# A change to a kernel

A Trainium2 kernel in Tile for eight cores. Each change is traced through the code before it is run; then its result is given, and at the end why.

## The inputs

From the reference program:

~~~python
kernel_name = 'mk_decoder_postln_d1_seqx_r4_bb1e98'
~~~

The reference program's inputs, by name, type and shape, before any split over the cores:

~~~text
x: bfloat16 [4, 1024, 256]
ctx_1024: bfloat16 [4, 77, 256]
L0_attn_Wq: bfloat16 [256, 256]
L0_attn_bq: bfloat16 [256]
L0_attn_Wk: bfloat16 [256, 256]
L0_attn_bk: bfloat16 [256]
L0_attn_Wv: bfloat16 [256, 256]
L0_attn_bv: bfloat16 [256]
L0_attn_Wo: bfloat16 [256, 256]
L0_attn_bo: bfloat16 [256]
L0_attn_layerscale: bfloat16 [256]
L0_xattn_wq_w: bfloat16 [256, 256]
L0_xattn_wq_b: bfloat16 [256]
L0_xattn_wk_w: bfloat16 [256, 256]
L0_xattn_wk_b: bfloat16 [256]
L0_xattn_wv_w: bfloat16 [256, 256]
L0_xattn_wv_b: bfloat16 [256]
L0_xattn_dense_w: bfloat16 [256, 256]
L0_xattn_dense_b: bfloat16 [256]
L0_ffn_W_r: bfloat16 [256, 256]
L0_ffn_W_k: bfloat16 [256, 256]
L0_ffn_W_v: bfloat16 [256, 256]
L0_ffn_mu_r: bfloat16 [256]
L0_ffn_mu_k: bfloat16 [256]
~~~

## The kernel

This version passes the check below.

~~~python
import math
import ml_dtypes
import numpy as np
import concourse.bass as bass
import concourse.tile as tile
from concourse import mybir
from concourse.kernels.custom_comms.operand import DstId, remote_transfer
from concourse.libnrt import PhysicalAddress, get_dma_mask_from_physical, logical_to_physical_core_id
BF = mybir.dt.bfloat16
F32 = mybir.dt.float32
I32 = mybir.dt.int32
AF = mybir.ActivationFunctionType
OP = mybir.AluOpType
ET = mybir.EngineType
AX = mybir.AxisListType.X
VECS = ["L0_attn_bq", "L0_attn_bk", "L0_attn_bv", "L0_attn_bo", "L0_attn_layerscale",
        "L0_xattn_wq_b", "L0_xattn_wk_b", "L0_xattn_wv_b", "L0_xattn_dense_b",
        "L0_ffn_mu_r", "L0_ffn_mu_k"]
MATS = ["L0_attn_Wk", "L0_attn_Wo", "L0_attn_Wv", "L0_attn_Wq",
        "L0_xattn_wk_w", "L0_xattn_wv_w", "L0_xattn_wq_w", "L0_xattn_dense_w",
        "L0_ffn_W_r", "L0_ffn_W_k", "L0_ffn_W_v"]
NK = 77
CH = 128
NCH = 5
ROWS = 8 * NK
HB = [0, 1, 3, 4, 5]
EPS = 1e-5
LOGIT_LIMIT = 76.0
ORDER = None
def input_shard_spec():
    return {"x": (("core_a", "core_b"), None, None),
            "ctx_1024": (("core_a", "core_b"), None, None)}
def _tables():
    bf = ml_dtypes.bfloat16
    ident = np.eye(128, dtype=np.float32)
    hm = np.zeros((128, 8), np.float32)
    for e in range(128):
        hm[e, e // 16] = 1
    rm = np.zeros((128, 2, NCH, 3), np.float32)
    for c in range(NCH):
        for p in range(CH):
            r = c * CH + p
            if r < ROWS:
                rm[p, :, c, r // NK - HB[c]] = 1
    tab = np.concatenate([ident, hm, rm.reshape(128, -1)], 1).astype(bf)
    sel = np.zeros((8, 8), np.float32)
    for r in range(1, 8, 2):
        sel[r, r - 1] = 1
    hind = np.zeros((32, 2, NCH * CH), np.float32)
    for h in range(16):
        hind[h, h // 8, (h % 8) * NK:(h % 8 + 1) * NK] = 1
        hind[16 + h] = hind[h]
    return tab, sel.astype(bf), hind.reshape(32, -1).astype(bf)
class Program:
    def __init__(self):
        self.steps = []
    def add(self, kind, fn):
        self.steps.append((kind, fn))
    def engine(self, kind, eng):
        prog = self
        class Recorder:
            def __getattr__(self, name):
                def call(*a, **k):
                    prog.add(kind, lambda: getattr(eng, name)(*a, **k))
                return call
        return Recorder()
    def issue(self, order):
        for i in order or range(len(self.steps)):
            self.steps[i][1]()
def kernel(tc: tile.TileContext, ins: dict, outs: list) -> None:
    nc = tc.nc
    x, ctxd, out = ins["x"], ins["ctx_1024"], outs[0]
    tab_np, sel_np, hind_np = _tables()
    tab_d = nc.inline_tensor(tab_np, name="ktab")
    sel_d = nc.inline_tensor(sel_np, name="ksel")
    hind_d = nc.inline_tensor(hind_np, name="khind")
    NT = tab_np.shape[1]
    prog = Program()
    V, S, G_ = prog.engine("V", nc.vector), prog.engine("S", nc.scalar), prog.engine("G", nc.gpsimd)
    SP = prog.engine("SP", nc.sync)
    mmr = nc.tensor.matmul
    with tc.sbuf_pool(name="sb", bufs=1) as sb, tc.psum_pool(name="ps", bufs=1) as pp:
        banks = [pp.tile([128, 512], F32, name=f"bank{i}") for i in range(8)]
        uniq = [0]
        def T(shape, dt=BF, name="t"):
            uniq[0] += 1
            return sb.tile(shape, dt, name=f"{name}_{uniq[0]}")
        def pe(*mms):
            def go():
                for o, l, r, st, sp in mms:
                    mmr(o, l, r, start=st, stop=sp)
            prog.add("P", go)
        halfp = nc.tensor.partition_id() % 2
        ones = T([128, 512], BF, "ones")
        V.memset(ones[:], 1.0)
        lnS = T([128, 1], F32, "lnS")
        V.memset(lnS[:], -math.log(1024.0))
        warm = T([128, 1], F32, "warm")
        S.activation(warm[:], lnS[:], AF.Sigmoid)
        mhalf = T([128, 8], F32, "mhalf")
        V.memset(mhalf[:], -0.5)
        tab = T([128, NT], BF, "tab")
        xn = T([128, 8, 256], BF, "xn")
        xv = x[0].rearrange("(i p) d -> p i d", p=128)
        W = {m: T([128, 2, 256], BF, m) for m in MATS}
        rowsA = T([5, 256], BF, "rowsA")
        rowsB = T([len(VECS) - 5, 256], BF, "rowsB")
        ctxn = T([NK, 256], BF, "ctxn")
        selt = T([128, 8], BF, "selt")
        hind = T([32, 2 * NCH * CH], BF, "hind")
        def loadw(eng, m):
            eng.dma_start(out=W[m][:], in_=ins[m][:, :].rearrange("(c p) d -> p c d", p=128))
        SP.dma_start(out=xn[:, 0:4, :], in_=xv[:, 0:4, :])
        S.dma_start(out=tab[:], in_=tab_d[:, :])
        SP.dma_start(out=xn[:, 4:8, :], in_=xv[:, 4:8, :])
        loadw(S, "L0_attn_Wk")
        SP.dma_start(out=rowsA[1:2, :], in_=ins["L0_attn_bk"][:].unsqueeze(0))
        SP.dma_start(out=rowsA[4:5, :], in_=ins["L0_attn_layerscale"][:].unsqueeze(0))
        loadw(S, "L0_attn_Wq")
        loadw(SP, "L0_attn_Wo")
        loadw(SP, "L0_attn_Wv")
        SP.dma_start(out=ctxn[:], in_=ctxd[0])
        for m in MATS[4:]:
            loadw(SP, m)
        for i, n in enumerate(VECS):
            if n in ("L0_attn_bk", "L0_attn_layerscale"):
                continue
            dst = rowsA[i:i + 1, :] if i < 5 else rowsB[i - 5:i - 4, :]
            G_.dma_start(out=dst, in_=ins[n][:].unsqueeze(0))
        def tables():
            pid = nc.sync.partition_id()
            nc.sync.dma_start(out=selt[:], in_=sel_d[bass.ds(pid, 1), :].partition_broadcast(128))
            nc.sync.dma_start(out=hind[:], in_=hind_d[:, :])
        prog.add("SP", tables)
        ident = tab[:, 0:128]
        hmask = tab[:, 128:136]
        rmask = tab[:, 136:136 + 30]
        def filler(n=1, w=512):
            for _ in range(n):
                pe((banks[7][:, 0:w], ones[:, 0:128], ones[:, 0:w], True, True))
        filler(4)
        cen = T([128, 2, 256], BF, "cen")
        V.memset(cen[:], -1.0 / 256)
        for c in range(2):
            V.tensor_scalar_add(cen[:, c, c * 128:(c + 1) * 128], ident, -1.0 / 256)
        def tmat(src, rhs, k):
            p = banks[k]
            pe(*[(p[:, dc * 256:(dc + 1) * 256], src[:, ec, dc * 128:(dc + 1) * 128], rhs[:, ec, :], ec == 0, ec == 1)
                 for dc in range(2) for ec in range(2)])
            return p
        def tplain(src, k):
            p = banks[k]
            pe(*[(p[:, dc * 256 + ec * 128:dc * 256 + ec * 128 + 128], src[:, ec, dc * 128:(dc + 1) * 128], ident,
                  True, True) for dc in range(2) for ec in range(2)])
            return p
        def wtile(name):
            return T([128, 2, 256], BF, name)
        def f2(t):
            return t[:].rearrange("p c e -> p (c e)")
        xT = T([128, 2, 1024], BF, "xT")
        WkT, WqT = wtile("WkT"), wtile("WqT")
        for b in range(2):
            for dc in range(2):
                p = banks[b * 2 + dc]
                pe(*[(p[:, i * 128:(i + 1) * 128], xn[:, b * 4 + i, dc * 128:(dc + 1) * 128], ident, True, True)
                     for i in range(4)])
                (V.tensor_copy if dc == 0 else S.copy)(xT[:, dc, b * 512:(b + 1) * 512], p[:])
            if b == 0:
                filler(1, 384)
                S.copy(f2(WkT), tmat(W["L0_attn_Wk"], cen, 4)[:])
        cols = T([128, 2, 16], F32, "cols")
        colb = T([128, 2, 16], BF, "colb")
        def mkcols(rows, lo, n, bank):
            cp = banks[bank]
            pe(*[(cp[:, dc * 16:dc * 16 + n], rows[:, dc * 128:dc * 128 + 128], ident[0:n, 0:n], True, True)
                 for dc in range(2)])
            V.tensor_copy(cols[:, :, lo:lo + n], cp[:, 0:32].rearrange("p (c n) -> p c n", c=2)[:, :, 0:n])
            V.tensor_copy(colb[:, :, lo:lo + n], cols[:, :, lo:lo + n])
        mkcols(rowsA, 0, 5, 6)
        bp = banks[6][:, 32:34]
        pe(*[(bp[:, ec:ec + 1], cen[:, c, ec * 128:(ec + 1) * 128], colb[:, c, 1:2], c == 0, c == 1)
             for ec in range(2) for c in range(2)])
        bkc = T([128, 2], F32, "bkc")
        V.tensor_copy(bkc[:], bp[:, 0:2])
        D = wtile("Dm")
        for c in range(2):
            V.tensor_scalar_mul(D[:, c, :], cen[:, c, :], cols[:, c, 4:5])
        WoD, WvoT = wtile("WoD"), wtile("WvoT")
        S.copy(f2(WqT), tmat(W["L0_attn_Wq"], cen, 5)[:])
        S.copy(f2(WoD), tmat(W["L0_attn_Wo"], D, 4)[:])
        kc = T([128, 2, 1024], BF, "kc")
        ksq = T([128, 2, 1024], BF, "ksq")
        def keys(b):
            for ec in range(2):
                p = banks[b * 2 + ec]
                pe(*[(p[:], WkT[:, dc, ec * 128:(ec + 1) * 128], xT[:, dc, b * 512:(b + 1) * 512], dc == 0, dc == 1)
                     for dc in range(2)])
                kk = kc[:, ec, b * 512:(b + 1) * 512]
                if ec == 0:
                    V.tensor_scalar_add(kk, p[:], bkc[:, ec:ec + 1])
                else:
                    S.activation(kk, p[:], AF.Identity, bias=bkc[:, ec:ec + 1])
                V.tensor_tensor(ksq[:, ec, b * 512:(b + 1) * 512], kk, kk, OP.mult)
        keys(0)
        def rsqrt(var, n):
            t = T([128, n], F32, "ve")
            G_.tensor_scalar_add(t[:], var[:], EPS)
            r = T([128, n], F32, "rs")
            G_.tensor_tensor(r[:], t[:], mhalf[:, 0:n], OP.pow)
            return r
        def norm_tile(yb, dsts, evac, bank, off=0):
            var = T([128, 1], F32, "var")
            S.activation(T([128, 256], BF, "junk")[:], yb, AF.Square, scale=1.0 / 16, accum_out=var[:])
            r = rsqrt(var, 1)
            dg = T([128, 128], BF, "dg")
            V.tensor_scalar_mul(dg[:], ident, r[:])
            o = banks[bank][:, off:off + 256]
            pe(*[(o[:, c * 128:(c + 1) * 128], yb[:, c * 128:(c + 1) * 128], dg[:], True, True) for c in range(2)])
            evac(dsts, o[:, 0:256].rearrange("p (c t) -> p c t", c=2))
            return r
        def xq(dc, t):
            return xT[:, dc, bass.ds(halfp * 512 + t * 128, 128)]
        qT = T([128, 2, 512], BF, "qT")
        def query(g, ev, bank, bank2):
            p = banks[bank]
            for j in range(2):
                o = p[:, j * 256:(j + 1) * 256]
                pe(*[(o, xq(dc, g * 2 + j), WqT[:, dc, :], dc == 0, False) for dc in range(2)],
                   *[(o, colb[:, c, 0:1].to_broadcast([128, 128]), cen[:, c, :], False, c == 1) for c in range(2)])
            yb = T([128, 2, 256], BF, "qb")
            ev(yb[:].rearrange("p j e -> p (j e)"), p[:])
            var = T([128, 2], F32, "qvar")
            for j in range(2):
                S.activation(T([128, 256], BF, "junk")[:], yb[:, j, :], AF.Square, scale=1.0 / 16, accum_out=var[:, j:j + 1])
            r = rsqrt(var, 2)
            o = banks[bank2]
            for j in range(2):
                dg = T([128, 128], BF, "dg")
                V.tensor_scalar_mul(dg[:], ident, r[:, j:j + 1])
                pe(*[(o[:, c * 256 + j * 128:c * 256 + (j + 1) * 128], yb[:, j, c * 128:(c + 1) * 128], dg[:], True, True)
                     for c in range(2)])
            ev(qT[:, :, g * 256:(g + 1) * 256], o[:].rearrange("p (c t) -> p c t", c=2))
        query(1, S.copy, 5, 7)
        keys(1)
        V.tensor_copy(f2(WvoT), tmat(W["L0_attn_Wv"], WoD, 4)[:])
        rk = T([128, 8], F32, "rk")
        rk0 = T([128, 8], F32, "rk0")
        for b in range(2):
            rp = banks[6][:, 64 + b * 32:96 + b * 32]
            pe(*[(rp[:, i:i + 1], ksq[:, ec, (b * 4 + i) * 128:(b * 4 + i) * 128 + 128], ones[:, 0:1], ec == 0, ec == 1)
                 for i in range(4) for ec in range(2)])
            V.tensor_scalar_add(rk0[:, b * 4:b * 4 + 4], rp[:, 0:4], 256 * EPS)
            G_.tensor_tensor(rk[:, b * 4:b * 4 + 4], rk0[:, b * 4:b * 4 + 4], mhalf[:, 0:4], OP.pow)
        bp = banks[4]
        pe(*[(bp[:, 0:256], colb[:, c, 2:3].to_broadcast([128, 128]), WoD[:, c, :], c == 0, c == 1) for c in range(2)])
        pe(*[(bp[:, 256:512], colb[:, c, 3:4].to_broadcast([128, 128]), D[:, c, :], c == 0, c == 1) for c in range(2)])
        bvoo = T([128, 512], F32, "bvoo")
        V.tensor_copy(bvoo[:], bp[:])
        bvo, boo = bvoo[:, 0:256], bvoo[:, 256:512]
        v2 = T([128, 8, 256], BF, "v2")
        for i in range(0, 8, 2):
            p = banks[i // 2]
            for u in range(2):
                pe(*[(p[:, u * 256:(u + 1) * 256], xT[:, dc, (i + u) * 128:(i + u + 1) * 128], WvoT[:, dc, :],
                      dc == 0, dc == 1) for dc in range(2)])
            V.tensor_tensor(v2[:, i:i + 2, :], p[:].rearrange("p (u e) -> p u e", u=2),
                            bvo.unsqueeze(1).to_broadcast([128, 2, 256]), OP.add)
        x1T = T([128, 2, 512], BF, "x1T")
        y1, r1, y2, r2, aos = [None] * 4, [None] * 4, [None] * 4, [None] * 4, [None] * 4
        def attention(g):
            at = T([128, 8, 256], BF, "at")
            acc = banks[4 if g else 7]
            for i in range(0, 8, 2):
                p = banks[(0, 1, 6)[i // 2 % 3]]
                for u in range(2):
                    pe(*[(p[:, u * 256:u * 256 + 256], kc[:, ec, (i + u) * 128:(i + u + 1) * 128],
                          qT[:, ec, g * 256:(g + 1) * 256], ec == 0, ec == 1) for ec in range(2)])
                for u in range(2):
                    S.activation(at[:, i + u, :], p[:, u * 256:u * 256 + 256], AF.Sigmoid, bias=lnS[:],
                                 scale=rk[:, i + u:i + u + 1])
                if i == 0:
                    pe(*[(acc[:, j * 256:j * 256 + 256], xq(dc, g * 2 + j), cen[:, dc, :], j + dc == 0, False)
                         for j in range(2) for dc in range(2)])
                for u in range(2):
                    pe(*[(acc[:, j * 256:j * 256 + 256], at[:, i + u, j * 128:(j + 1) * 128], v2[:, i + u, :],
                          False, i + u == 7 and j == 1) for j in range(2)])
            for j in range(2):
                t = g * 2 + j
                y1[t] = T([128, 256], BF, "y1b")
                V.tensor_tensor(y1[t][:], acc[:, j * 256:j * 256 + 256], boo, OP.add)
                r1[t] = norm_tile(y1[t][:], x1T[:, :, t * 128:(t + 1) * 128], V.tensor_copy, 5, j * 256)
        query(0, V.tensor_copy, 5, 7)
        attention(1)
        mkcols(rowsB, 5, 6, 2)
        wkT, wvT, wqT = wtile("wkT"), wtile("wvT"), wtile("wqT")
        V.tensor_copy(f2(wkT), tplain(W["L0_xattn_wk_w"], 3)[:])
        ctxT = T([128, 2, 3, NK], BF, "ctxT")
        p = banks[2]
        pe(*[(p[:, c * 128:c * 128 + NK], ctxn[:, c * 128:(c + 1) * 128], ident[0:NK, 0:NK], True, True)
             for c in range(2)])
        for c in range(2):
            V.tensor_copy(ctxT[:, c, :, :], p[:, c * 128:c * 128 + NK].unsqueeze(1).to_broadcast([128, 3, NK]))
        V.tensor_copy(f2(wqT), tplain(W["L0_xattn_wq_w"], 3)[:])
        p = banks[2]
        pe(*[(p[:, ec * 128:ec * 128 + NK], wkT[:, c, ec * 128:(ec + 1) * 128], ctxT[:, c, 0, :], c == 0, c == 1)
             for ec in range(2) for c in range(2)])
        kT = T([128, 2, NK], BF, "kT")
        Kbd = T([128, 2, NCH * CH], BF, "Kbd")
        G_.memset(Kbd[:, :, ROWS:], 0.0)
        for ec in range(2):
            V.tensor_scalar_add(kT[:, ec, :], p[:, ec * 128:ec * 128 + NK], cols[:, ec, 6:7])
            G_.tensor_tensor(Kbd[:, ec, 0:ROWS].rearrange("p (h k) -> p h k", h=8),
                             kT[:, ec, :].unsqueeze(1).to_broadcast([128, 8, NK]),
                             hmask.unsqueeze(2).to_broadcast([128, 8, NK]), OP.mult)
        q2 = [None, None]
        def xquery(g):
            p = banks[4 if g else 5]
            for hf in range(2):
                pe(*[(p[:, hf * 256:(hf + 1) * 256], wqT[:, dc, hf * 128:(hf + 1) * 128],
                      x1T[:, dc, g * 256:(g + 1) * 256], dc == 0, dc == 1) for dc in range(2)])
            q2[g] = T([128, 2, 256], BF, "q2")
            for hf in range(2):
                V.tensor_scalar_add(q2[g][:, hf, :], p[:, hf * 256:(hf + 1) * 256], cols[:, hf, 5:6])
        p = banks[3]
        pe(*[(p[:, hf * 128:(hf + 1) * 128], wqT[:, c, hf * 128:(hf + 1) * 128], wqT[:, c, hf * 128:(hf + 1) * 128],
              c == 0, c == 1) for hf in range(2) for c in range(2)])
        gram = T([128, 2, 128], BF, "gram")
        for hf in range(2):
            V.tensor_tensor(gram[:, hf, :].rearrange("p (h e) -> p h e", h=8),
                            p[:, hf * 128:(hf + 1) * 128].rearrange("p (h e) -> p h e", h=8),
                            hmask.unsqueeze(2).to_broadcast([128, 8, 16]), OP.mult)
        p = banks[2]
        pe(*[(p[:, hf * 128:hf * 128 + NK], gram[:, hf, :], kT[:, hf, :], True, True) for hf in range(2)])
        kk2 = T([128, 2, 2, NK], BF, "kk2")
        for hf in range(2):
            V.tensor_tensor(kk2[:, hf, 0, :], kT[:, hf, :], p[:, hf * 128:hf * 128 + NK], OP.mult)
            V.tensor_scalar_mul(kk2[:, hf, 1, :], kT[:, hf, :], cols[:, hf, 5:6])
        p = banks[3]
        pe(*[(p[0:8, hf * 256:hf * 256 + 2 * NK], hmask, kk2[:, hf].rearrange("p a k -> p (a k)"), True, True)
             for hf in range(2)])
        pg = p[0:8, :].rearrange("p (f n) -> p f n", f=2)
        n2, cb = pg[:, :, 0:NK], pg[:, :, NK:2 * NK]
        ca = T([8, 2, NK], F32, "ca")
        V.tensor_scalar(ca[:], cb, 1.01, None, OP.mult)
        cn = T([8, 2, NK], F32, "cn")
        V.tensor_scalar(cn[:], ca[:], -1.0, None, OP.mult)
        V.tensor_tensor(ca[:], ca[:], cn[:], OP.max)
        room = T([8, 2, NK], F32, "room")
        V.tensor_scalar(room[:], ca[:], -1.0, 4.0 * LOGIT_LIMIT, OP.mult, OP.add)
        V.tensor_scalar(room[:], room[:], 0.0, None, OP.max)
        V.tensor_tensor(room[:], room[:], room[:], OP.mult)
        over = T([8, 2, NK], F32, "over")
        V.scalar_tensor_tensor(over[:], n2, 264.0, room[:], OP.mult, OP.is_gt)
        ocnt = T([8, 1], F32, "ocnt")
        V.tensor_reduce(ocnt[:], over[:], mybir.AxisListType.XY, OP.max)
        ocb = T([8, 1], BF, "ocb")
        V.tensor_copy(ocb[:], ocnt[:])
        p = banks[2]
        pe((p[0:1, 0:1], ocb[:], ones[0:8, 0:1], True, True))
        flag = T([1, 1], I32, "flag")
        V.tensor_copy(flag[:], p[0:1, 0:1])
        bad = []
        prog.add("L", lambda: bad.append(nc.values_load(flag[0:1, 0:1], engines=[ET.PE, ET.Activation, ET.DVE],
                                                        min_val=0, max_val=8)))
        attention(0)
        xquery(1)
        x2T = T([128, 2, 513], BF, "x2T")
        hsend = T([128, 2], BF, "hsend")
        hall = T([128, 8, 2], BF, "hall")
        P = [T([CH, 10, 256], BF, "P") for _ in range(2)]
        def probs(g):
            for c2 in range(5):
                p = banks[(0, 1, 6, 0, 1)[c2]]
                for u in range(2):
                    hf, cc = divmod(c2 * 2 + u, NCH)
                    pe((p[:, u * 256:(u + 1) * 256], Kbd[:, hf, cc * CH:(cc + 1) * CH], q2[g][:, hf, :], True, True))
                S.activation(P[g][:, c2 * 2:c2 * 2 + 2, :].rearrange("p a b -> p (a b)"), p[:], AF.Exp, scale=0.25)
        negm = T([128, 2, 32], BF, "negm")
        mx = T([128, 16], F32, "mx")
        mrest = T([128, 16], F32, "mrest")
        nmT = T([32, 256], BF, "nmT")
        def true_max(g):
            with tc.If(bad[0] > 0):
                b0, b1 = banks[0], banks[1]
                for j in range(2):
                    for hf in range(2):
                        for c in range(2):
                            w = 4 * NK
                            mmr(b0[:, 0:w], q2[g][:, hf, j * 128:(j + 1) * 128], Kbd[:, hf, c * w:(c + 1) * w],
                                start=True, stop=True)
                            nc.vector.tensor_reduce(mx[:, hf * 8 + c * 4:hf * 8 + c * 4 + 4],
                                                    b0[:, 0:w].rearrange("p (h k) -> p h k", h=4), AX, OP.max)
                    nc.vector.tensor_scalar_mul(negm[:, j, 0:16], mx[:], -1.0)
                    nc.vector.tensor_tensor(mrest[:], mx[:], negm[:, j, 0:16], OP.add)
                    nc.vector.tensor_scalar_mul(negm[:, j, 16:32], mrest[:], -1.0)
                    mmr(b1[0:32, j * 128:(j + 1) * 128], negm[:, j, :], ident, start=True, stop=True)
                    nc.vector.tensor_copy(nmT[:, j * 128:(j + 1) * 128], b1[0:32, j * 128:(j + 1) * 128])
                for n in range(2 * NCH):
                    hf, cc = divmod(n, NCH)
                    mmr(b0[:, 0:256], Kbd[:, hf, cc * CH:(cc + 1) * CH], q2[g][:, hf, :], start=True, stop=False)
                    mmr(b0[:, 0:256], hind[:, (hf * NCH + cc) * CH:(hf * NCH + cc + 1) * CH], nmT[:], start=False, stop=True)
                    nc.scalar.activation(P[g][:, n, :], b0[:, 0:256], AF.Exp, scale=0.25)
        probs(1)
        prog.add("I", lambda: true_max(1))
        xquery(0)
        V.tensor_copy(f2(wvT), tplain(W["L0_xattn_wv_w"], 3)[:])
        vp = banks[2]
        for hf in range(2):
            pe(*[(vp[0:CH, (hf * NCH + c) * 48:(hf * NCH + c + 1) * 48],
                  ctxT[:, cc, :, :].rearrange("p a b -> p (a b)")[:, (c * CH) % NK:(c * CH) % NK + CH],
                  wvT[:, cc, hf * 128 + HB[c] * 16:hf * 128 + HB[c] * 16 + 48], cc == 0, cc == 1)
                 for c in range(NCH) for cc in range(2)])
        VW = T([CH, 10, 3, 17], BF, "VW")
        V.tensor_tensor(VW[:, :, :, 0:16].rearrange("p a b j -> p (a b) j"),
                        vp[0:CH, 0:480].rearrange("p (a j) -> p a j", j=16),
                        rmask.unsqueeze(2).to_broadcast([CH, 30, 16]), OP.mult)
        G_.tensor_copy(VW[:, :, :, 16:17].rearrange("p a b j -> p (a b) j"), rmask.unsqueeze(2))
        VW0 = T([CH, 2, 8, 17], BF, "VW0")
        G_.memset(VW0[:], 0.0)
        for hf in range(2):
            G_.tensor_copy(VW0[:, hf, 0:3, :], VW[:, hf * NCH, :, :])
        dT = wtile("dT")
        S.copy(f2(dT), tmat(W["L0_xattn_dense_w"], cen, 3)[:])
        p = banks[2]
        pe(*[(p[0:1, 0:256], colb[:, c, 8:9], cen[:, c, :], c == 0, False) for c in range(2)],
           *[(p[0:1, 0:256], colb[:, c, 7:8], dT[:, c, :], False, c == 1) for c in range(2)])
        drow = T([128, 256], BF, "drow")
        G_.memset(drow[:], 0.0)
        S.copy(drow[0:1, :], p[0:1, 0:256])
        def weighted(t):
            g, j = divmod(t, 2)
            p = banks[2 + j]
            for hf in range(2):
                mms = []
                for c in range(NCH):
                    l = P[g][:, hf * NCH + c, j * 128:(j + 1) * 128]
                    if c == 0:
                        mms.append((p[:, hf * 136:hf * 136 + 136], l, VW0[:, hf].rearrange("p a b -> p (a b)"), True, False))
                    else:
                        mms.append((p[:, hf * 136 + HB[c] * 17:hf * 136 + HB[c] * 17 + 51], l,
                                    VW[:, hf * NCH + c].rearrange("p a b -> p (a b)"), False, c == NCH - 1))
                pe(*mms)
            pv = p[:, 0:272].rearrange("p (h e) -> p h e", e=17)
            rd = T([128, 16], F32, "rd")
            V.reciprocal(rd[:], pv[:, :, 16])
            ao = T([128, 256], BF, "ao")
            V.tensor_tensor(ao[:].rearrange("p (h e) -> p h e", e=16), pv[:, :, 0:16],
                            rd[:].unsqueeze(2).to_broadcast([128, 16, 16]), OP.mult)
            aos[t] = ao
        weighted(3)
        weighted(2)
        probs(0)
        prog.add("I", lambda: true_max(0))
        omu = T([128, 2, 2], F32, "omu")
        V.tensor_scalar(omu[:], cols[:, :, 9:11], -1.0, 1.0, OP.mult, OP.add)
        WrA, WrB, WfA, WfB = wtile("WrA"), wtile("WrB"), wtile("WfA"), wtile("WfB")
        for src, a, b, vi in (("L0_ffn_W_k", WfA, WfB, 1), ("L0_ffn_W_r", WrA, WrB, 0)):
            p = tplain(W[src], 4)
            for c in range(2):
                S.mul(a[:, c, :], p[:, c * 256:(c + 1) * 256], cols[:, c, 9 + vi:10 + vi])
                V.tensor_scalar_mul(b[:, c, :], p[:, c * 256:(c + 1) * 256], omu[:, c, vi:vi + 1])
        WfV = wtile("WfV")
        S.mul(f2(WfV), tplain(W["L0_ffn_W_v"], 4)[:], 0.5)
        def dense(t, b0):
            ao = aos[t]
            p = banks[b0]
            aoT = T([128, 256], BF, "aoT")
            pe(*[(p[:, c * 128:(c + 1) * 128], ao[:, c * 128:(c + 1) * 128], ident, True, True) for c in range(2)])
            S.copy(aoT[:], p[:, 0:256])
            filler()
            pe(*[(p[:, 256:512], aoT[:, c * 128:(c + 1) * 128], dT[:, c, :], c == 0, False) for c in range(2)],
               (p[:, 256:512], ones[:, 0:128], drow[:], False, True))
            y2[t] = T([128, 256], BF, "y2b")
            V.scalar_tensor_tensor(y2[t][:], y1[t][:], r1[t][:], p[:, 256:512], OP.mult, OP.add)
            filler()
            r2[t] = norm_tile(y2[t][:], x2T[:, :, 1 + t * 128:1 + (t + 1) * 128], V.tensor_copy, b0)
        mine = T([128, 4, 256], BF, "mine")
        every = T([128, 8, 4, 256], BF, "every")
        def ffn(t, b0, b1):
            o1 = 1 + t * 128
            pk = banks[b0]
            AB = ((0, o1), (1, o1 - 1))
            for ec in range(2):
                pe(*[(pk[:, ec * 128:(ec + 1) * 128], (WfA, WfB)[s][:, dc, ec * 128:(ec + 1) * 128], x2T[:, dc, o:o + 128],
                      s + dc == 0, s + dc == 2) for s, o in AB for dc in range(2)])
            kr = T([128, 256], BF, "kr")
            S.activation(kr[:], pk[:, 0:256], AF.Relu)
            ka = T([128, 256], BF, "ka")
            V.tensor_tensor(ka[:], kr[:], kr[:], OP.mult)
            pr = banks[b1]
            pe(*[(pr[:, 0:256], x2T[:, dc, o:o + 128], (WrA, WrB)[s][:, dc, :], s + dc == 0, s + dc == 2)
                 for s, o in AB for dc in range(2)])
            th = T([128, 256], F32, "th")
            S.activation(th[:], pr[:, 0:256], AF.Tanh, scale=0.5)
            pv = pk[:, 256:512]
            pe(*[(pv[:, 0:256], ka[:, dc * 128:(dc + 1) * 128], WfV[:, dc, :], dc == 0, dc == 1) for dc in range(2)])
            u = T([128, 256], F32, "u")
            V.scalar_tensor_tensor(u[:], th[:], 1.0, pv[:, 0:256], OP.add, OP.mult)
            y3 = T([128, 256], F32, "y3")
            ssum = T([128, 1], F32, "ssum")
            V.scalar_tensor_tensor(y3[:], y2[t][:], r2[t][:], u[:], OP.mult, OP.add, accum_out=ssum[:])
            ssq = T([128, 1], F32, "ssq3")
            S.activation(T([128, 256], BF, "junk")[:], y3[:], AF.Square, scale=1.0 / 16, accum_out=ssq[:])
            mean = T([128, 1], F32, "mean")
            V.tensor_scalar_mul(mean[:], ssum[:], 1.0 / 256)
            msq = T([128, 1], F32, "msq")
            V.scalar_tensor_tensor(msq[:], mean[:], -1.0, mean[:], OP.mult, OP.mult)
            vv = T([128, 1], F32, "vv")
            G_.tensor_scalar(vv[:], ssq[:], msq[:], EPS, OP.add, OP.add)
            r = T([128, 1], F32, "r3")
            G_.tensor_tensor(r[:], vv[:], mhalf[:, 0:1], OP.pow)
            V.tensor_scalar(mine[:, t, :], y3[:], mean[:], r[:], OP.subtract, OP.mult)
        dense(3, 5)
        V.tensor_copy(hsend[:], x2T[:, :, 512])
        cctx = tc.collective(replica_groups=[list(range(8))], shared_outs=[hall[:], every[:]], sems=5)
        cc = cctx.__enter__()
        def send_halo():
            cc.remote_dma_broadcast_einops(hall[:], hsend[:], remote_sem=cc.sems[4], repeat="R p f -> S p R f")
            cc.wait_inc(cc.sems[4], 16, acquire=[hall[:]])
        prog.add("GH", send_halo)
        dense(2, 6)
        weighted(0)
        weighted(1)
        dense(0, 0)
        dense(1, 1)
        hm = T([128, 2, 8], F32, "hm")
        V.tensor_tensor(hm[:], hall[:].rearrange("p r c -> p c r"), selt[:].unsqueeze(1).to_broadcast([128, 2, 8]), OP.mult)
        hr = T([128, 2], F32, "hr")
        V.tensor_reduce(hr[:], hm[:], AX, OP.add)
        V.tensor_copy(x2T[:, :, 0], hr[:])
        outv = out[:, :, :].flatten_outer_dims().rearrange("(r j p) d -> p r j d", r=8, j=4, p=128)
        ffn(3, 4, 5)
        def send_all():
            cc.remote_dma_broadcast_einops(every[:, :, 3, :], mine[:, 3, :], remote_sem=cc.sems[3], repeat="R p f -> S p R f")
            cc.wait_inc(cc.sems[3], 16, acquire=[every[:, :, 3, :]])
        prog.add("GB", send_all)
        def gather_to_rank0(tiles, early=()):
            for arm in tc.SwitchCoreId([ET.Pool, ET.SP], n=256):
                rank = arm.logical % 8
                root = logical_to_physical_core_id(arm.logical - rank, arm.node_id_4 & 1, trn_type="TRN2")
                pa = PhysicalAddress.from_phys(root)
                mask = get_dma_mask_from_physical(arm.pa.phys, root)
                for t in tiles:
                    cc.remote_dma_fused([remote_transfer(
                        dst_ids=[DstId(rid=pa.rid, pnc=pa.pnc)], dma_engine_mask=mask,
                        remote_sem=cc.sems[t].sem, src=mine[:, t, :], dst=every[:, rank, t, :])])
                if rank == 0:
                    total = 0
                    for r in range(8):
                        ph = logical_to_physical_core_id(arm.logical + r, arm.node_id_4 & 1, trn_type="TRN2")
                        total += bin(get_dma_mask_from_physical(ph, root)).count("1")
                    for t in tiles:
                        cc.wait_inc(cc.sems[t], total, acquire=[every[:, :, t, :]])
                    for t in (*early, *tiles):
                        nc.sync.dma_start(out=outv[:, :, t, :], in_=every[:, :, t, :])
        ffn(0, 0, 3)
        ffn(2, 6, 2)
        prog.add("GS", lambda: gather_to_rank0((0, 2), (3,)))
        ffn(1, 1, 5)
        prog.add("GS", lambda: gather_to_rank0((1,)))
        prog.issue(ORDER)
        cctx.__exit__(None, None, None)
~~~

## The check

Each version is built for the chip and then run in the instruction-level simulator with its race detector on. The run must end, and the outputs must be finite and agree with the reference within bounds. A version can fail by a data race, a semaphore race, a deadlock, NaN or inf, wrong values, a read of memory that it has not written, or a refusal by the build. The simulator fills memory that was never written with NaN and refuses most reads of bytes that still belong to an earlier tile. Tile gives a tile its slot at its first write; tiles of one tag take their slots in the order in which the code first writes them, while other ready work may be reordered; a deadlock over slots is found when the kernel is built. The race detector takes semaphore waits and drains, with what follows from them, as order. Queue order serves between TensorE's matmuls and transposes, except in the row-tile case below; on another engine it does not order a compute instruction's write after an earlier compute instruction's read, whatever the distance. It also counts as data races, when nothing orders them, two engines on one PSUM bank and 32-partition quadrant, reads included; two matmuls from different row tiles of one tiling mode into one bank and quadrant; and two Pool instructions in which different Q7 cores both read or both write the same 16 partitions, the cores being counted from each operand's start partition. A wait on an engine's compute instruction covers its earlier compute instructions. Most reads of SBUF or PSUM bytes last written under another tensor's name are refused, padding included.

## Change 1, to the kernel above

~~~diff
--- before.py
+++ after.py
@@ -26,7 +26,27 @@
 HB = [0, 1, 3, 4, 5]
 EPS = 1e-5
 LOGIT_LIMIT = 76.0
-ORDER = None
+ORDER = [
+    4, 5, 6, 7, 8, 9, 10, 11, 12, 13, 14, 15, 16, 17, 18, 19, 20, 21, 22, 23, 24, 25, 26, 27, 28, 29, 30, 3,
+    1, 35, 0, 31, 2, 32, 33, 34, 42, 37, 40, 36, 38, 41, 39, 45, 47, 43, 46, 56, 44, 49, 57, 50, 63, 55, 51,
+    169, 54, 48, 264, 60, 270, 263, 58, 66, 59, 67, 84, 68, 52, 81, 85, 70, 69, 107, 53, 61, 64, 71, 108, 72,
+    82, 92, 65, 95, 75, 93, 73, 62, 96, 98, 94, 86, 99, 97, 74, 76, 78, 77, 87, 100, 104, 88, 119, 79, 120,
+    126, 109, 105, 121, 101, 102, 80, 111, 123, 83, 110, 106, 124, 122, 89, 112, 127, 113, 90, 161, 128, 138,
+    162, 91, 139, 129, 132, 133, 116, 114, 166, 103, 115, 134, 117, 125, 118, 140, 130, 158, 131, 141, 167,
+    136, 199, 135, 159, 296, 160, 163, 195, 164, 196, 137, 165, 197, 142, 143, 198, 202, 144, 203, 174, 151,
+    145, 208, 175, 168, 204, 146, 209, 176, 147, 170, 200, 205, 179, 214, 172, 171, 210, 148, 177, 181, 215,
+    152, 178, 149, 201, 180, 216, 150, 182, 153, 206, 211, 154, 183, 207, 184, 217, 212, 173, 155, 213, 185,
+    156, 186, 218, 187, 219, 157, 188, 234, 220, 235, 189, 221, 227, 258, 236, 222, 228, 311, 223, 190, 314,
+    259, 241, 229, 238, 239, 244, 230, 242, 224, 240, 267, 191, 237, 243, 231, 225, 192, 247, 248, 226, 268,
+    245, 250, 193, 251, 246, 232, 260, 233, 261, 249, 297, 262, 254, 252, 255, 325, 298, 265, 256, 269, 266,
+    299, 328, 257, 345, 300, 348, 271, 357, 301, 360, 194, 302, 253, 280, 303, 281, 283, 272, 282, 304, 273,
+    284, 286, 274, 287, 285, 289, 275, 290, 288, 309, 276, 292, 310, 293, 277, 291, 312, 278, 294, 279, 313,
+    305, 295, 306, 315, 335, 336, 339, 316, 340, 337, 323, 317, 338, 307, 324, 341, 343, 308, 318, 326, 342,
+    344, 319, 355, 327, 346, 356, 320, 329, 358, 347, 330, 331, 349, 359, 321, 350, 361, 332, 322, 351, 333,
+    334, 362, 352, 363, 374, 364, 353, 375, 365, 354, 370, 371, 366, 367, 372, 368, 417, 401, 373, 418, 369,
+    402, 419, 386, 403, 387, 405, 404, 388, 420, 407, 389, 406, 390, 408, 392, 391, 409, 376, 421, 393, 410,
+    411, 423, 412, 394, 422, 413, 396, 414, 395, 424, 397, 425, 398, 427, 399, 426, 428, 415, 429, 400, 430,
+    377, 378, 416, 431, 379, 380, 381, 432, 382, 383, 384, 385]
 def input_shard_spec():
     return {"x": (("core_a", "core_b"), None, None),
             "ctx_1024": (("core_a", "core_b"), None, None)}
@@ -558,5 +578,6 @@
         prog.add("GS", lambda: gather_to_rank0((0, 2), (3,)))
         ffn(1, 1, 5)
         prog.add("GS", lambda: gather_to_rank0((1,)))
-        prog.issue(ORDER)
+        with tc.manual_schedule():
+            prog.issue(ORDER)
         cctx.__exit__(None, None, None)
~~~

### Trace

1. The diff, hunk by hunk.
 - `ORDER = None` becomes a list of indices. `Program.issue` then runs `self.steps[i][1]()` in that sequence, so the trace order of every buffer and bank access changes.
 - `prog.issue(ORDER)` is wrapped in `with tc.manual_schedule():`. No shape, pool, tag or operand changes.

2. Numbering the steps makes the list readable.
 - 0-3 are ones, lnS, warm, mhalf; 4-30 are loads (7 matrices at 14-20, 9 rows at 21-29, `tables` at 30). 31-34 are the fillers, 35-37 cen, 38-48 xT and WkT, 49-51 `mkcols(rowsA)`.
 - 60-65 are keys(0), 66-77 query(1), 78-83 keys(1), 95-106 v2, 107-118 query(0), 119-157 attention(1). 169 clears Kbd and 194 loads the flag.
 - 195-233 are attention(0), 238-252 probs(1), 253 `true_max(1)`, 280-294 probs(0), 295 `true_max(0)`. 309-320 are dense(3), 321 hsend, 322 `send_halo`, 323-366 the other dense and weighted calls, 367-369 the halo row.
 - 370-384 are ffn(3) and 385 is `send_all`. 386-400 are ffn(0), 401-415 ffn(2), 416 `gather_to_rank0((0, 2), (3,))`, 417-431 ffn(1), 432 `gather_to_rank0((1,))`.
 - The count ends at 432, which is also the largest entry in the list.

3. Start of the list: 4..30, 3, 1, 35, 0, 31, 2, ... Does a reader precede its writer? 31 reads `ones` after 0, and 2 reads `lnS` after 1. 43 (tmat with cen) follows 36 and 37. 63 (bank 1) follows 44 (WkT) and 41, which emptied bank 1. 58 follows 54 and 55 (D). 66 follows 57, 46, 48 and 51. No inversion there.

4. Bank reuse in the middle.
 - Bank 4: 58, 59, 84, 85, 92, 93, 94, then 123, which starts the accumulator. All of 124, 125, 130, 131, 136, 137, 142 lie between 123 and 143, and 143 carries the stop. 144 and 151 read afterwards.
 - Bank 0: 97 reads before 119; 121 and 122 read before 138; 140 and 141 read before 195; 197 and 198 read before 214. Bank 6: 53 reads before 86, and 87 and 90 read before 132.
 - Bank 7: 118 reads before 199 starts the next accumulator. The filler 311 follows 220 and 227, the last readers of that accumulator.
 These orders hold.

5. Is the accumulator of attention(0) still whole? 199 is the only start. 200, 201, 206, 207, 212, 213, 218 and 219 follow, with 219 last. Bank 7 has no other writer between 199 and 311. That closes.

6. Cross-attention and flag. 169 precedes 171 and 173. 182 follows 178-181, and 183 and 189 read bank 3 before 258 overwrites it. 191, 192, 193 precede 194, and 194 precedes 253, so `bad[0]` exists when `true_max` runs.
 - 253 follows 252, the last Exp of probs(1), and precedes 280, 272 and 276. 295 follows 294 and precedes 335 and 339. The fallback therefore still overwrites P after the ordinary exponentials and before its consumers.
 - The early 263 and 264 write `VW[..., 16:17]` and `VW0`; 262 writes columns 0 to 15; 265 and 266 copy after all three.

7. Halo and ffn. 320 precedes 321, then 322 sends. 367 reads `hall` after 322, and 369 writes `x2T[:, :, 0]` before 386 reads offset 0. 374 reads columns 384 to 511 after 334. 417 reads column 128 after 354, and 401 reads column 256 after 366. 421 rewrites bank 5 after 375. Clean.

8. The tail is `... 415, 429, 400, 430, 377, 378, 416, 431, 379, 380, 381, 432, 382, 383, 384, 385`. 416 follows 400 and 415, so `mine` tiles 0 and 2 are ready. 432 follows 431. But 416 has `early = (3,)`. What has written tile 3 by then?
 - The only writer of `every[:, :, 3, :]` is `send_all`: `cc.remote_dma_broadcast_einops(every[:, :, 3, :], mine[:, 3, :], remote_sem=cc.sems[3], ...)`, with `cc.wait_inc(cc.sems[3], 16, acquire=[every[:, :, 3, :]])`. That is step 385, the last entry.
 - `mine[:, 3, :]` itself is written at 384, after 416.

9. On rank 0, step 416 by hand. Tiles 0 and 2 are sent, then `cc.wait_inc(cc.sems[t], total, acquire=[every[:, :, t, :]])` runs for t = 0 and 2 only. The loop `for t in (*early, *tiles)` visits 3, 0, 2. Its first trip is `nc.sync.dma_start(out=outv[:, :, 3, :], in_=every[:, :, 3, :])`. In the original order 385 preceded 416, so the acquire on sems[3] came first. Now no wait on sems[3] has been traced.

10. Could another wait order that read behind the eight tile-3 broadcasts? The waits on sems[0] and sems[2] prove that each rank sent tiles 0 and 2. Each rank sends those in its own 416, before its own 384 and 385, so they say nothing of tile 3. sems[4] belongs to the halo and is earlier still. Nothing covers it.

11. Could the reverse order hold, the writes coming after the read? On rank 0 its own 385 is traced after the read, so a local wait may hold back its own copy. Ranks 1 to 7 run 384 and 385 with no wait on rank 0's output DMA; their arm of 416 sends and moves on. Their writes into rank 0's `every[:, r, 3, :]` are unordered with rank 0's SP read. The Trainium skill's DMA page says nothing orders DMAs across the 16 engines and that the ordering available is the completion semaphore; none links these two.

12. What would the read return? No earlier step writes those bytes, so if it runs before the broadcasts it takes NaN fill into output tile 3, and nothing rewrites that output later. Thus two symptoms share one cause: an unordered read against remote writes, and unwritten bytes reaching the output. Whether the simulator objects to a DMA carrying NaN is not shown.

13. Weighing. Everything except the tail keeps its order. The fault at 416 is certain on every schedule for rank 0. The missing order between its read of `every[:, :, 3, :]` and the other ranks' sems[3] broadcasts is a data race by construction, seen when a remote write lands. NaN in output tile 3 or a complaint about unwritten bytes is the close alternative. The forecast is a data race.

Verdict before the run: it fails with a data race (chance of passing: 3 in 100).

### Result

The version read memory that it had not written, or went out of bounds.

~~~text
concourse.bass_interp.WorkerFailure: Worker process crashed during simulation: 1 (exit code 1)
Worker 1 raised RuntimeError: Attempt to read data for sbuf tensor every_124_233 (id: 129) accessed memory that's uninitialized
~~~

## Trying a fix

Steps 8, 9 and 12 found this fault: `every_124_233` is `every`, whose tile 3 step 416 stores before `send_all`, step 385, is issued. The repair puts 382 to 385 before 416; shifting `early` to 432 would not help, because 385 follows that too.

~~~diff
--- before.py
+++ after.py
@@ -47,5 +47,5 @@
     402, 419, 386, 403, 387, 405, 404, 388, 420, 407, 389, 406, 390, 408, 392, 391, 409, 376, 421, 393, 410,
     411, 423, 412, 394, 422, 413, 396, 414, 395, 424, 397, 425, 398, 427, 399, 426, 428, 415, 429, 400, 430,
-    377, 378, 416, 431, 379, 380, 381, 432, 382, 383, 384, 385]
+    377, 378, 379, 380, 381, 382, 383, 384, 385, 416, 431, 432]
 def input_shard_spec():
     return {"x": (("core_a", "core_b"), None, None),
~~~

With 385 before 416, the broadcasts and the acquire on `cc.sems[3]` precede the tile 3 store, as in the passing kernel. 416 still follows 400 and 415, and 432 follows 431. Every index remains once, and no bank access changes order, since 377 is the last reader of bank 4. The remaining risk is a race elsewhere in the reordered list that the crash hid; the bank and buffer orders checked show none. Chance of passing: 86 in 100.

The patched version passed the check.

In the patched list tile 3 is stored after its acquire, and that version passed the check; it was not run on a chip. The text before the diff said "382 to 385 before 416", but the failing list put 379 to 381 after 416 too. Step 382 reads the `ssq` of 379 and the `msq` of 381, so the patch moves all seven. It cures the fault and keeps the rest of the list. It gives up sending tiles 0 and 2 ahead of those seven steps.

## Why change 1 failed

A `cc.wait_inc` orders its own core's later accesses to the buffers in `acquire=`. The waits traced before the tile 3 store in step 416 acquire `hall` and tiles 0 and 2, so they do not hold it. With `ORDER = None`, 385 preceded 416 and its acquire protected this read.

A chip would be harmed (not run): the Trainium skill's DMA page says only the full completion count shows that data landed, so output tile 3 could hold old bytes.

The trace in hindsight. Steps 8 to 10 reached the real cause; the ranking in steps 12 and 13 went wrong. Step 12 wrote "Whether the simulator objects to a DMA carrying NaN is not shown", treating the matter as NaN transport. The check as stated fails a version for a read of memory that it has not written, so the read itself is the failure.

Step 13 then put the race first. The printed list shows that each core reaches 384 and 385 only after 416, with 431, 432 and the ffn(3) steps 379 to 383 in between, so the read was likely to come before any write. The missing order is real as well, and the check lists a data race as a failure, but no run shows that report. The patched version removes both, because 385 precedes 416.

To carry over. When a reorder moves a consumer ahead of the step that both sends a buffer's only data and declares its `acquire`, ask first whether the bytes have been written at all: the unwritten read can be met before the race with the late writes.
